# A change to a kernel

A Trainium2 kernel in Tile for eight cores. Each change is traced through the code before it is run; then its result is given, and at the end why.

## The inputs

From the reference program:

~~~python
kernel_name = 'mk_adaln_ffn_d1_seqx_r8_5de5d0'
~~~

The reference program's inputs, by name, type and shape, before any split over the cores:

~~~text
x: bfloat16 [32, 32, 256]
cond_2048: bfloat16 [32, 256]
L0_cond_ada_w: bfloat16 [256, 1536]
L0_cond_ada_b: bfloat16 [1536]
L0_cond_qkv_w: bfloat16 [256, 6144]
L0_cond_qkv_b: bfloat16 [6144]
L0_cond_out_w: bfloat16 [2048, 256]
L0_cond_out_b: bfloat16 [256]
L0_cond_ffn_w1: bfloat16 [256, 1024]
L0_cond_ffn_b1: bfloat16 [1024]
L0_cond_ffn_w2: bfloat16 [1024, 256]
L0_cond_ffn_b2: bfloat16 [256]
L0_ffn_w1: bfloat16 [1024, 256]
L0_ffn_g1: bfloat16 [256]
L0_ffn_w2: bfloat16 [1024, 256]
L0_ffn_g2: bfloat16 [256]
L0_ffn_w3: bfloat16 [256, 1024]
L0_ffn_g3: bfloat16 [1024]
~~~

## The kernel

This version passes the check below.

~~~python
from concourse import mybir
from concourse.libnrt import PhysicalAddress, get_dma_mask_from_physical
from concourse.replica_groups import logical_to_physical_core_id
BF = mybir.dt.bfloat16
F16 = mybir.dt.float16
F32 = mybir.dt.float32
ALU = mybir.AluOpType
ACT = mybir.ActivationFunctionType
AX = mybir.AxisListType
ENG = mybir.EngineType
CORES = ("core_a", "core_b", "hbm")
ATANH_HALF = 0.5493061443340549
MAGIC = 1536.0
GROUPS = [list(range(8))]
LN_TABLES = "natural_log_exp_and_others"
def input_shard_spec():
    return {
        "x": (CORES, None, None),
        "cond_2048": (CORES, None),
        "L0_ffn_w1": (CORES, None),
        "L0_ffn_w2": (CORES, None),
        "L0_ffn_w3": (None, CORES),
    }
def kernel(tc, ins, outs):
    nc = tc.nc
    with (
        tc.sbuf_pool(name="sb", bufs=1) as sb,
        tc.psum_pool(name="ps", bufs=1) as ps,
        tc.manual_schedule(engines={ENG.PE, ENG.DVE, ENG.Activation, ENG.Pool, ENG.SP}),
    ):
        body(tc, nc, ins, outs[0], sb, ps)
def body(tc, nc, ins, out, sb, ps):
    P = 128
    DH_SCALE = 128 ** -0.5
    V, A, G, T, SP = nc.vector, nc.scalar, nc.gpsimd, nc.tensor, nc.sync
    def flat(ap):
        return ap.rearrange("p a b -> p (a b)")
    def mm(n=512, dt=F32, name="mm"):
        return ps.tile([P, n], dt, name=name, tag="mm", bufs=6)
    x_t = sb.tile([P, 256], BF, name="x_t")
    SP.dma_start(out=x_t[:], in_=ins["x"].rearrange("b t d -> (b t) d"))
    cond = sb.tile([P, 256], BF, name="cond")
    SP.dma_start(out=cond[:], in_=ins["cond_2048"][:, :].unsqueeze(1).to_broadcast([4, 32, 256]))
    ada_w = sb.tile([P, 2, 1536], BF, name="ada_w")
    ada_src = ins["L0_cond_ada_w"].rearrange("(k p) n -> p k n", p=P)
    def load_ada(a, b):
        SP.dma_start(out=ada_w[:, :, a:b], in_=ada_src[:, :, a:b])
    load_ada(256, 512)
    load_ada(0, 256)
    qb = sb.tile([16, P], BF, name="qb")
    wqk = [sb.tile([P, 2, 2, 512], BF, name=f"wqk{g}") for g in range(4)]
    wv = [sb.tile([P, 2, 512], BF, name=f"wv{g}") for g in range(4)]
    qkv_src = ins["L0_cond_qkv_w"].rearrange("(k p) (j n) -> p k j n", p=P, j=3)
    wsh = sb.tile([P, 3, 256], BF, name="wsh")
    for g in range(4):
        for j in range(2):
            SP.dma_start(out=wqk[g][:, :, j, :], in_=qkv_src[:, :, j, g * 512:(g + 1) * 512])
            if g == 0 and j == 0:
                SP.dma_start(out=qb[:], in_=ins["L0_cond_qkv_b"][0:2048].rearrange("(r d) -> r d", d=P))
    for g in range(4):
        SP.dma_start(out=wv[g][:], in_=qkv_src[:, :, 2, g * 512:(g + 1) * 512])
    wo = [sb.tile([P, 4, 256], BF, name=f"wo{g}") for g in range(4)]
    wo_src = ins["L0_cond_out_w"].rearrange("(h p) n -> p h n", p=P)
    for g in range(4):
        if g == 3:
            load_ada(512, 768)
        SP.dma_start(out=wo[g][:], in_=wo_src[:, g * 4:(g + 1) * 4, :])
    SP.dma_start(out=wsh[:, 0, :], in_=ins["L0_ffn_w1"][:, :])
    SP.dma_start(out=wsh[:, 1, :], in_=ins["L0_ffn_w2"][:, :])
    SP.dma_start(out=wsh[:, 2, :].rearrange("p (a h) -> p a h", a=2), in_=ins["L0_ffn_w3"].rearrange("(a p) h -> p a h", p=P))
    load_ada(768, 1536)
    wf1 = sb.tile([P, 2, 1024], BF, name="wf1")
    wf2 = sb.tile([P, 8, 256], BF, name="wf2")
    gb = sb.tile([P, 2, 256], BF, name="gb")
    g3b = sb.tile([P, 1024], BF, name="g3b")
    SP.dma_start(out=wf1[:], in_=ins["L0_cond_ffn_w1"].rearrange("(k p) n -> p k n", p=P))
    def load_rest():
        SP.dma_start(out=wf2[:], in_=ins["L0_cond_ffn_w2"].rearrange("(k p) n -> p k n", p=P))
        SP.dma_start(out=gb[:, 0, :], in_=ins["L0_ffn_g1"][:].partition_broadcast(P))
        SP.dma_start(out=gb[:, 1, :], in_=ins["L0_ffn_g2"][:].partition_broadcast(P))
        SP.dma_start(out=g3b[:], in_=ins["L0_ffn_g3"][:].partition_broadcast(P))
    A.preload_act_table_set(LN_TABLES)
    rows = sb.tile([1, 1536 + 256 + 256 + 2048], BF, name="rows")
    adab, outb, b2r, vbr = (rows[:, a:b] for a, b in ((0, 1536), (1536, 1792), (1792, 2048), (2048, 4096)))
    G.dma_start(out=adab, in_=ins["L0_cond_ada_b"][:].unsqueeze(0))
    ident = sb.tile([P, P], BF, name="ident")
    V.memset(ident[:], 0.0)
    G.affine_select(out=ident[:], in_=ident[:], pattern=[[-1, P]], compare_op=ALU.not_equal, fill=1.0, base=0, channel_multiplier=1)
    junk_w = sb.tile([P, 512], BF, name="junk_w")
    V.memset(junk_w[:], 0.0)
    ones_row = sb.tile([1, P], BF, name="ones_row")
    V.memset(ones_row[:], 1.0)
    eps = sb.tile([P, 3], F32, name="eps")
    V.memset(eps[:, 0:1], 1e-6)
    V.memset(eps[:, 1:2], 1e-8)
    V.memset(eps[:, 2:3], 14.054527699)
    yall = sb.tile([P, 7, 256], BF, name="yall")
    mhalf = sb.tile([P, 1], F32, name="mhalf")
    V.memset(mhalf[:], -0.5)
    ones_mat = sb.tile([P, P], F32, name="ones_mat")
    V.memset(ones_mat[:], 1.0)
    G.dma_start(out=vbr, in_=ins["L0_cond_qkv_b"][4096:6144].unsqueeze(0))
    G.dma_start(out=outb, in_=ins["L0_cond_out_b"][:].unsqueeze(0))
    b1c = sb.tile([4, 2, P], BF, name="b1c")
    G.dma_start(out=b1c[:], in_=ins["L0_cond_ffn_b1"].rearrange("(c r d) -> r c d", c=2, d=P))
    G.dma_start(out=b2r, in_=ins["L0_cond_ffn_b2"][:].unsqueeze(0))
    ident16 = sb.tile([P, P], F16, name="ident16")
    G.tensor_copy(out=ident16[:], in_=ident[:])
    chunk_sel = sb.tile([4, 512], BF, name="chunk_sel")
    G.memset(chunk_sel[:], 1.0)
    G.affine_select(out=chunk_sel[:], in_=chunk_sel[:], pattern=[[1, 512]], compare_op=ALU.is_ge, fill=0.0, base=0, channel_multiplier=-P)
    G.affine_select(out=chunk_sel[:], in_=chunk_sel[:], pattern=[[-1, 512]], compare_op=ALU.is_ge, fill=0.0, base=P - 1, channel_multiplier=P)
    G.memset(yall[:], 0.0)
    neg_ident = sb.tile([P, P], BF, name="neg_ident")
    G.tensor_scalar(out=neg_ident[:], in0=ident[:], scalar1=-1.0, scalar2=None, op0=ALU.mult)
    junk_ps = ps.tile([P, 512], F32, name="junk_ps", tag="junk", bufs=1)
    def warm(n, cols=128):
        for _ in range(n):
            T.matmul(junk_ps[:, 0:cols], junk_w[:, 0:128], junk_w[:, 0:cols], start=True, stop=True)
    def ln_stats(src, tag):
        st = sb.tile([P, 6], F32, name=f"st{tag}")
        mv = sb.tile([P, 2], F32, name=f"mv{tag}")
        V.bn_stats(out=st[:], in_=src)
        V.bn_aggr(out=mv[:], in_=st[:])
        return mv
    def rsqrt(src, which, tag, bias=None):
        l = sb.tile([P, 1], F32, name=f"lnv{tag}")
        A.activation(out=l[:], in_=src, func=ACT.Ln, bias=eps[:, which:which + 1])
        r = sb.tile([P, 1], F32, name=f"rstd{tag}")
        if bias is None:
            A.activation(out=r[:], in_=l[:], func=ACT.Exp, scale=-0.5)
        else:
            A.activation(out=r[:], in_=l[:], func=ACT.Exp, scale=-0.5, bias=bias)
        return r
    def transposed(m, tag):
        tp = mm(256, BF, name=f"modps{tag}")
        for k in range(2):
            T.transpose(tp[:, k * P:(k + 1) * P], m[:, k * P:(k + 1) * P], ident[:])
        mT = sb.tile([P, 2, P], BF, name=f"modT{tag}")
        V.tensor_copy(out=flat(mT[:]), in_=tp[:])
        return mT
    warm(5, 512)
    cps = mm(256, BF, name="cps")
    for k in range(2):
        T.transpose(cps[:, k * P:(k + 1) * P], cond[:, k * P:(k + 1) * P], ident[:])
    condT = sb.tile([P, 2, P], BF, name="condT")
    A.copy(out=flat(condT[:]), in_=cps[:])
    mv1 = ln_stats(x_t[:], "1")
    rstd1 = rsqrt(mv1[:, 1:2], 0, "1")
    xc = sb.tile([P, 256], BF, name="xc")
    V.tensor_scalar(out=xc[:], in0=x_t[:], scalar1=mv1[:, 0:1], scalar2=None, op0=ALU.subtract)
    def ada_bias(a, b):
        pa = mm(b - a, name=f"adaps{a}")
        T.matmul(pa[:], ones_row[:], adab[:, a:b], start=True, stop=False)
        return pa
    def ada_main(pa, a, b):
        for k in range(2):
            T.matmul(pa[:], condT[:, k, :], ada_w[:, k, a:b], start=False, stop=(k == 1))
    def ada_part(a, b):
        pa = ada_bias(a, b)
        ada_main(pa, a, b)
        return pa
    scale1 = ada_bias(256, 512)
    shift1 = ada_bias(0, 256)
    warm(1)
    ada_main(scale1, 256, 512)
    ada_main(shift1, 0, 256)
    modt = sb.tile([P, 256], F32, name="modt1")
    V.scalar_tensor_tensor(out=modt[:], in0=scale1[:], scalar=1.0, in1=xc[:], op0=ALU.add, op1=ALU.mult)
    mod = sb.tile([P, 256], BF, name="mod1")
    V.scalar_tensor_tensor(out=mod[:], in0=modt[:], scalar=rstd1[:], in1=shift1[:], op0=ALU.mult, op1=ALU.add)
    warm(5)
    x1T = transposed(mod, "1")
    warm(2)
    bps = mm(16, BF, name="bps")
    T.transpose(bps[:], qb[:], ident[0:16, 0:16])
    qbT = sb.tile([P, 16], F32, name="qbT")
    A.copy(out=qbT[:], in_=bps[:])
    asum = sb.tile([P, 3], F32, name="asum")
    asq = sb.tile([P, 256], BF, name="asq")
    asum_all = sb.tile([P, 8, 3], F32, name="asum_all")
    q_sb = sb.tile([P, 16, P], BF, name="q_sb")
    k_sb = sb.tile([P, 16, P], BF, name="k_sb")
    v_sb = sb.tile([P, 16, P], BF, name="v_sb")
    aT = sb.tile([P, 16, P], BF, name="aT")
    S = {}
    e_in = sb.tile([P, 16, 32], F32, name="e_in")
    e_out = sb.tile([P, 16, 32], BF, name="e_out")
    p_sb = sb.tile([P, 16, 32], BF, name="p_sb")
    pT = sb.tile([P, 16, 32], BF, name="pT")
    smax = sb.tile([P, 16], F32, name="smax")
    ssum = sb.tile([P, 16], F32, name="ssum")
    rsum = sb.tile([P, 16], F32, name="rsum")
    def proj_qk(g):
        hs = slice(g * 4, (g + 1) * 4)
        for j, dst in enumerate((q_sb, k_sb)):
            pp = mm(name=f"qk{g}{j}")
            for h in range(4):
                for k in range(2):
                    T.matmul(pp[:, h * P:(h + 1) * P], wqk[g][:, k, j, h * P:(h + 1) * P], x1T[:, k, :], start=(k == 0), stop=(k == 1))
            if j == 0:
                V.tensor_tensor(
                    out=dst[:, hs, :], in0=pp[:].rearrange("p (h t) -> p h t", h=4),
                    in1=qbT[:, hs].unsqueeze(2).to_broadcast([P, 4, P]), op=ALU.add)
            else:
                A.copy(out=flat(dst[:, hs, :]), in_=pp[:])
    def scores(g):
        c = g // 2
        if g % 2 == 0:
            S[c] = mm(256, name=f"S{c}")
        for i in range(4):
            h = g * 4 + i
            for b in range(4):
                r = slice(b * 32, (b + 1) * 32)
                T.matmul(S[c][r, (h % 8) * 32:(h % 8) * 32 + 32], q_sb[:, h, r], k_sb[:, h, r], start=True, stop=True)
    def s_view(c):
        return S[c][:].rearrange("p (h s) -> p h s", h=8)
    def soft_max(c):
        hs = slice(c * 8, c * 8 + 8)
        V.tensor_reduce(out=smax[:, hs], in_=s_view(c), axis=AX.X, op=ALU.max)
    def exp_act(c):
        hs = slice(c * 8, c * 8 + 8)
        A.activation(out=flat(e_out[:, hs, :]), in_=flat(e_in[:, hs, :]), func=ACT.Exp, scale=DH_SCALE)
    def soft_exp(c, defer=False):
        hs = slice(c * 8, c * 8 + 8)
        V.tensor_tensor(out=e_in[:, hs, :], in0=s_view(c), in1=smax[:, hs].unsqueeze(2).to_broadcast([P, 8, 32]), op=ALU.subtract)
        if not defer:
            exp_act(c)
    def soft_sum(c):
        hs = slice(c * 8, c * 8 + 8)
        V.tensor_reduce(out=ssum[:, hs], in_=e_out[:, hs, :], axis=AX.X, op=ALU.add)
    def soft_rcp(c):
        hs = slice(c * 8, c * 8 + 8)
        V.reciprocal(out=rsum[:, hs], in_=ssum[:, hs])
    def soft_norm(c, eng):
        hs = slice(c * 8, c * 8 + 8)
        eng.tensor_tensor(out=p_sb[:, hs, :], in0=e_out[:, hs, :], in1=rsum[:, hs].unsqueeze(2).to_broadcast([P, 8, 32]), op=ALU.mult)
    def soft_t(c):
        hs = slice(c * 8, c * 8 + 8)
        V.transpose(out=flat(pT[:, hs, :]), in_=flat(p_sb[:, hs, :]))
    def proj_v(g):
        pv = mm(name=f"v{g}")
        T.matmul(pv[:], ones_row[:], vbr[:, g * 512:(g + 1) * 512], start=True, stop=False)
        for k in range(2):
            T.matmul(pv[:], x1T[:, k, :], wv[g][:, k, :], start=False, stop=(k == 1))
        A.copy(out=flat(v_sb[:, g * 4:(g + 1) * 4, :]), in_=pv[:])
    def attend(c):
        po = [mm(256, name=f"o{c}{b}") for b in range(4)]
        for i in range(8):
            h = c * 8 + i
            for b in range(4):
                r = slice(b * 32, (b + 1) * 32)
                T.matmul(po[b][:, i * 32:i * 32 + 32], v_sb[r, h, :], pT[r, h, :], start=True, stop=True)
        return po
    def evac(c, po, batches, eng):
        for b in batches:
            dst = aT[:, c * 8:c * 8 + 8, b * 32:(b + 1) * 32]
            src = po[b][:].rearrange("p (h t) -> p h t", h=8)
            (A.copy if eng is A else V.tensor_copy)(out=dst, in_=src)
    acc = ps.tile([P, 256], F32, name="acc", tag="acc", bufs=1)
    def out_proj(g):
        for h in range(g * 4, g * 4 + 4):
            T.matmul(acc[:], aT[:, h, :], wo[g][:, h % 4, :], start=False, stop=(h == 15))
    proj_qk(0)
    proj_qk(1)
    scores(0)
    proj_qk(2)
    scores(1)
    soft_max(0)
    proj_qk(3)
    soft_exp(0)
    scores(2)
    proj_v(0)
    scores(3)
    soft_sum(0)
    soft_max(1)
    soft_rcp(0)
    soft_exp(1)
    soft_norm(0, G)
    proj_v(1)
    soft_t(0)
    soft_sum(1)
    soft_rcp(1)
    proj_v(2)
    po0 = attend(0)
    evac(0, po0, (0, 1), A)
    proj_v(3)
    soft_norm(1, V)
    soft_t(1)
    evac(0, po0, (2, 3), V)
    T.matmul(acc[:], ones_row[:], outb, start=True, stop=False)
    ada = sb.tile([P, 1024], F32, name="ada")
    gate1, shift2, scale2p, gate2 = (ada[:, i * 256:(i + 1) * 256] for i in range(4))
    a1 = ada_part(512, 768)
    po1 = attend(1)
    evac(1, po1, (0, 1), A)
    evac(1, po1, (2, 3), V)
    out_proj(0)
    out_proj(1)
    A.copy(out=gate1, in_=a1[:])
    for i in range(3):
        A.activation(out=asq[:], in_=wsh[:, i, :], func=ACT.Abs, accum_out=asum[:, i:i + 1])
    with tc.collective(replica_groups=GROUPS, shared_outs=[asum_all[:]], sems=1) as cc:
        inc = cc.remote_dma_broadcast_einops(asum_all[:], asum[:], remote_sem=cc.sems[0], repeat="R p f -> S p R f")
        cc.wait_inc(cc.sems[0], inc, acquire=[asum_all[:]])
    G.memset(wf2[0:1, 0, 0:2], 0.0)
    load_rest()
    out_proj(2)
    out_proj(3)
    a2 = ada_part(768, 1280)
    A.copy(out=shift2, in_=a2[:, 0:256])
    A.activation(out=scale2p, in_=a2[:, 256:512], func=ACT.Copy, bias=1.0)
    a3 = ada_part(1280, 1536)
    xr = sb.tile([P, 256], F32, name="xr")
    V.tensor_tensor(out=xr[:], in0=acc[:], in1=gate1, op=ALU.mult)
    V.tensor_tensor(out=xr[:], in0=xr[:], in1=x_t[:], op=ALU.add)
    mv2 = ln_stats(xr[:], "2")
    rstd2 = rsqrt(mv2[:, 1:2], 0, "2")
    modt2 = sb.tile([P, 256], F32, name="modt2")
    V.scalar_tensor_tensor(out=modt2[:], in0=xr[:], scalar=mv2[:, 0:1], in1=scale2p, op0=ALU.subtract, op1=ALU.mult)
    mod2 = sb.tile([P, 256], BF, name="mod2")
    V.scalar_tensor_tensor(out=mod2[:], in0=modt2[:], scalar=rstd2[:], in1=shift2, op0=ALU.mult, op1=ALU.add)
    hps = [mm(name=f"h{half}") for half in range(2)]
    for half in range(2):
        T.matmul(hps[half][:], b1c[:, half, :], chunk_sel[:], start=True, stop=False)
    asumr = sb.tile([P, 3], F32, name="asumr")
    V.tensor_reduce(out=asumr[:], in_=asum_all[:].rearrange("p r f -> p f r"), axis=AX.X, op=ALU.add)
    V.tensor_copy(out=gate2, in_=a3[:])
    warm(2, 512)
    x2T = transposed(mod2, "2")
    tot = mm(3, name="tot")
    T.matmul(tot[:], ones_mat[:], asumr[:], start=True, stop=True)
    warm(2)
    A.preload_act_table_set("gelu_and_others")
    def ffn1(half):
        for i in range(4):
            m = half * 4 + i
            cols = slice(m * P, (m + 1) * P)
            o = hps[half][:, i * P:(i + 1) * P]
            for k in range(2):
                T.matmul(o, wf1[:, k, cols], x2T[:, k, :], start=False, stop=(i == 3 and k == 1))
    ffn1(0)
    ffn1(1)
    thr = sb.tile([P, 6], F32, name="thr")
    V.tensor_scalar(out=thr[:, 0:3], in0=tot[:], scalar1=ATANH_HALF / 262144.0, scalar2=ATANH_HALF * 1e-8, op0=ALU.mult, op1=ALU.add)
    V.tensor_scalar(out=thr[:, 3:6], in0=tot[:], scalar1=-ATANH_HALF / 262144.0, scalar2=-ATANH_HALF * 1e-8, op0=ALU.mult, op1=ALU.add)
    s3 = sb.tile([P, 3], F32, name="s3")
    V.tensor_scalar(out=s3[:], in0=tot[:], scalar1=1.0 / 262144.0, scalar2=None, op0=ALU.mult)
    tern = sb.tile([P, 768], BF, name="tern")
    tg = sb.tile([P, 3, 256], BF, name="tg")
    tl = sb.tile([P, 3, 256], BF, name="tl")
    def compare(i):
        V.tensor_scalar(out=tg[:, i, :], in0=wsh[:, i, :], scalar1=thr[:, i:i + 1], scalar2=None, op0=ALU.is_gt)
        V.tensor_scalar(out=tl[:, i, :], in0=wsh[:, i, :], scalar1=thr[:, 3 + i:4 + i], scalar2=None, op0=ALU.is_lt)
    def tern_t(dst, i):
        for k in range(2):
            o = dst[:, k * P:(k + 1) * P]
            T.matmul(o, tg[:, i, k * P:(k + 1) * P], ident[:], start=True, stop=False)
            T.matmul(o, tl[:, i, k * P:(k + 1) * P], neg_ident[:], start=False, stop=True)
    hT = sb.tile([P, 8, P], BF, name="hT")
    for half in range(2):
        A.activation(out=flat(hT[:, half * 4:half * 4 + 4, :]), in_=hps[half][:], func=ACT.Gelu)
    A.preload_act_table_set(LN_TABLES)
    lns = sb.tile([P, 6], F32, name="lns")
    A.activation(out=lns[:, 0:3], in_=s3[:], func=ACT.Ln, bias=1.0, scale=1.0)
    A.activation(out=lns[:, 3:6], in_=s3[:], func=ACT.Ln, bias=1.0, scale=-1.0)
    acc2 = ps.tile([P, 256], F32, name="acc2", tag="acc", bufs=1)
    T.matmul(acc2[:], ones_row[:], b2r, start=True, stop=False)
    def ffn2(half):
        for m in range(half * 4, half * 4 + 4):
            T.matmul(acc2[:], hT[:, m, :], wf2[:, m, :], start=False, stop=(m == 7))
    for i in range(3):
        compare(i)
    tps = mm(512, name="tps")
    for i in range(2):
        tern_t(tps[:, i * 256:(i + 1) * 256], i)
    ffn2(0)
    ffn2(1)
    tps2 = mm(256, name="tps2")
    tern_t(tps2[:], 2)
    V.tensor_copy(out=tern[:, 0:512], in_=tps[:])
    A.copy(out=tern[:, 512:768], in_=tps2[:])
    wt = sb.tile([P, 8, 512], BF, name="wt")
    w3t = sb.tile([P, 8, 256], BF, name="w3t")
    with tc.collective(replica_groups=GROUPS, shared_outs=[wt[:], w3t[:]], sems=2) as cc:
        inc = [cc.remote_dma_broadcast_einops(dst[:], src, remote_sem=sem, repeat="R p f -> S p R f")
               for dst, src, sem in ((wt, tern[:, 0:512], cc.sems[0]), (w3t, tern[:, 512:768], cc.sems[1]))]
        cc.wait_inc(cc.sems[0], inc[0], acquire=[wt[:]])
        cc.wait_inc(cc.sems[1], inc[1], acquire=[w3t[:]])
    kap = sb.tile([P, 3], F32, name="kap")
    G.tensor_tensor(out=kap[:], in0=lns[:, 0:3], in1=lns[:, 3:6], op=ALU.subtract)
    G.tensor_scalar(out=kap[:], in0=kap[:], scalar1=0.5 / 127.0 / 127e4, scalar2=None, op0=ALU.mult)
    x3 = sb.tile([P, 256], F32, name="x3")
    V.tensor_tensor(out=x3[:], in0=acc2[:], in1=gate2, op=ALU.mult)
    V.tensor_tensor(out=x3[:], in0=x3[:], in1=xr[:], op=ALU.add)
    warm(11, 512)
    junk = sb.tile([P, 256], F32, name="junk")
    ss = sb.tile([P, 1], F32, name="ss")
    A.activation(out=junk[:], in_=x3[:], func=ACT.Square, scale=1.0 / 16.0, accum_out=ss[:])
    ex = rsqrt(ss[:], 1, "x", bias=eps[:, 2:3])
    A.preload_act_table_set("silu_and_others")
    xg = sb.tile([P, 2, 256], F32, name="xg")
    M12 = sb.tile([P, 2], F32, name="M12")
    G.tensor_tensor(out=xg[:, 1, :], in0=x3[:], in1=gb[:, 1, :], op=ALU.mult)
    V.tensor_tensor(out=xg[:, 0, :], in0=x3[:], in1=gb[:, 0, :], op=ALU.mult)
    for i in range(2):
        V.tensor_reduce(out=M12[:, i:i + 1], in_=xg[:, i, :], axis=AX.X, op=ALU.max, apply_absolute_value=True)
    rM12 = sb.tile([P, 2], F32, name="rM12")
    V.reciprocal(out=rM12[:], in_=M12[:])
    c12 = sb.tile([P, 2], F32, name="c12")
    V.tensor_scalar(out=c12[:], in0=rM12[:], scalar1=127.0, scalar2=ex[:], op0=ALU.mult, op1=ALU.min)
    qx = sb.tile([P, 2, 256], F16, name="qx")
    qT = sb.tile([P, 4, P], BF, name="qT")
    r12 = sb.tile([P, 2], F32, name="r12")
    qps = [mm(256, F16, name=f"qps{i}") for i in range(2)]
    for i in range(2):
        V.tensor_scalar(out=qx[:, i, :], in0=xg[:, i, :], scalar1=c12[:, i:i + 1], scalar2=MAGIC, op0=ALU.mult, op1=ALU.add)
        for k in range(2):
            T.transpose(qps[i][:, k * P:(k + 1) * P], qx[:, i, k * P:(k + 1) * P], ident16[:])
    A.activation(out=flat(qT[:, 0:2, :]), in_=qps[0][:], func=ACT.Copy, bias=-MAGIC)
    V.tensor_scalar(out=flat(qT[:, 2:4, :]), in0=qps[1][:], scalar1=-MAGIC, scalar2=None, op0=ALU.add)
    V.tensor_scalar(out=r12[:], in0=M12[:], scalar1=ex[:], scalar2=127.0, op0=ALU.mult, op1=ALU.max)
    V.tensor_tensor(out=r12[:], in0=r12[:], in1=kap[:, 0:2], op=ALU.mult)
    gp = {}
    for half in range(2):
        for i in range(2):
            gp[i, half] = mm(name=f"glu{i}{half}")
            for k in range(2):
                T.matmul(gp[i, half][:], qT[:, i * 2 + k, :], wt[:, half * 4:half * 4 + 4, i * 256 + k * P:i * 256 + (k + 1) * P], start=(k == 0), stop=(k == 1))
    warm(14, 512)
    sl = sb.tile([P, 1024], F32, name="sl")
    hh = sb.tile([P, 1024], BF, name="hh")
    hg = sb.tile([P, 1024], BF, name="hg")
    junk2 = sb.tile([P, 1024], BF, name="junk2")
    ss3 = sb.tile([P, 2], F32, name="ss3")
    M3 = sb.tile([P, 1], F32, name="M3")
    er2 = sb.tile([P, 1], F32, name="er2")
    V.tensor_tensor(out=er2[:], in0=r12[:, 1:2], in1=r12[:, 1:2], op=ALU.mult)
    V.reciprocal(out=er2[:], in_=er2[:])
    V.tensor_scalar(out=er2[:], in0=er2[:], scalar1=1e-8 / 127e4 ** 2, scalar2=None, op0=ALU.mult)
    half_cols = [slice(0, 512), slice(512, 1024)]
    for half, cs in enumerate(half_cols):
        A.activation(out=sl[:, cs], in_=gp[0, half][:], func=ACT.Silu, scale=r12[:, 0:1])
    for half, cs in enumerate(half_cols):
        V.tensor_tensor(out=hh[:, cs], in0=gp[1, half][:], in1=sl[:, cs], op=ALU.mult)
        A.activation(out=junk2[:, cs], in_=hh[:, cs], func=ACT.Square, scale=1.0 / 32.0 / 127e4, accum_out=ss3[:, half:half + 1])
        V.tensor_tensor(out=hg[:, cs], in0=hh[:, cs], in1=g3b[:, cs], op=ALU.mult)
    V.tensor_reduce(out=M3[:], in_=hg[:], axis=AX.X, op=ALU.max, apply_absolute_value=True)
    st3 = sb.tile([P, 1], F32, name="st3")
    G.tensor_scalar(out=st3[:], in0=ss3[:, 0:1], scalar1=ss3[:, 1:2], scalar2=er2[:], op0=ALU.add, op1=ALU.add)
    e3 = sb.tile([P, 1], F32, name="e3")
    G.tensor_tensor(out=e3[:], in0=st3[:], in1=mhalf[:], op=ALU.pow)
    rm3 = sb.tile([P, 1], F32, name="rm3")
    V.reciprocal(out=rm3[:], in_=M3[:])
    c3 = sb.tile([P, 1], F32, name="c3")
    V.tensor_scalar(out=c3[:], in0=rm3[:], scalar1=127.0, scalar2=e3[:], op0=ALU.mult, op1=ALU.min)
    q3 = sb.tile([P, 1024], F16, name="q3")
    q3T = sb.tile([P, 8, P], BF, name="q3T")
    tps3 = []
    for half, cs in enumerate(half_cols):
        V.tensor_scalar(out=q3[:, cs], in0=hg[:, cs], scalar1=c3[:], scalar2=MAGIC, op0=ALU.mult, op1=ALU.add)
        tps3.append([mm(256, F16, name=f"q3ps{half}{j}") for j in range(2)])
        for i in range(4):
            m = half * 4 + i
            T.transpose(tps3[half][i // 2][:, (i % 2) * P:(i % 2 + 1) * P], q3[:, m * P:(m + 1) * P], ident16[:])
    for half in range(2):
        V.tensor_scalar(out=flat(q3T[:, half * 4:half * 4 + 2, :]), in0=tps3[half][0][:], scalar1=-MAGIC, scalar2=None, op0=ALU.add)
        A.activation(out=flat(q3T[:, half * 4 + 2:half * 4 + 4, :]), in_=tps3[half][1][:], func=ACT.Copy, bias=-MAGIC)
    r3 = sb.tile([P, 1], F32, name="r3")
    V.tensor_scalar(out=r3[:], in0=M3[:], scalar1=e3[:], scalar2=127.0, op0=ALU.mult, op1=ALU.max)
    V.tensor_tensor(out=r3[:], in0=r3[:], in1=kap[:, 2:3], op=ALU.mult)
    y = sb.tile([P, 256], BF, name="y")
    for cs in (slice(0, P), slice(P, 256)):
        acc3 = mm(P, name=f"acc3{cs.start}")
        for m in range(8):
            T.matmul(acc3[:], q3T[:, m, :], w3t[:, m, cs], start=(m == 0), stop=(m == 7))
        V.scalar_tensor_tensor(out=y[:, cs], in0=acc3[:], scalar=r3[:], in1=x_t[:, cs], op0=ALU.mult, op1=ALU.add)
    out_v = out.rearrange("(r a) b f -> (a b) r f", r=8)
    with tc.collective(replica_groups=GROUPS, shared_outs=[yall[:]], sems=1) as cc:
        for arm in tc.SwitchCoreId([ENG.Pool]):
            rank = arm.logical % 8
            root = arm.logical - rank
            def phys(r):
                return logical_to_physical_core_id(root + r, arm.node_id_4)
            dst = PhysicalAddress.from_phys(phys(0), node_id=arm.node_id_4)
            if rank:
                for cs in (slice(0, P), slice(P, 256)):
                    cc.remote_dma(
                        yall[:, rank - 1, cs], y[:, cs], remote_sem=cc.sems[0], pid=dst.pnc, routing_id=dst.rid,
                        dma_engine_mask=get_dma_mask_from_physical(arm.pa.phys, dst.phys))
            else:
                cc.wait_entry_barrier(synchronizes=[yall[:]])
                inc = 2 * sum(get_dma_mask_from_physical(phys(r), phys(0)).bit_count() for r in range(1, 8))
                cc.wait_inc(cc.sems[0], inc, acquire=[yall[:]])
    SP.dma_start(out=out_v[:, 0, :], in_=y[:])
    SP.dma_start(out=out_v[:, 1:8, :], in_=yall[:])
~~~

## The check

Each version is built for the chip and then run in the instruction-level simulator with its race detector on. The run must end, and the outputs must be finite and agree with the reference within bounds. A version can fail by a data race, a semaphore race, a deadlock, NaN or inf, wrong values, a read of memory that it has not written, or a refusal by the build. The simulator fills memory that was never written with NaN and refuses most reads of bytes that still belong to an earlier tile. Tile gives a tile its slot at its first write; tiles of one tag take their slots in the order in which the code first writes them, while other ready work may be reordered; a deadlock over slots is found when the kernel is built.

## Change 1, to the kernel above

~~~diff
--- before.py
+++ after.py
@@ -1,3 +1,4 @@
+from contextlib import ExitStack
 from concourse import mybir
 from concourse.libnrt import PhysicalAddress, get_dma_mask_from_physical
 from concourse.replica_groups import logical_to_physical_core_id
@@ -26,10 +27,11 @@
     with (
         tc.sbuf_pool(name="sb", bufs=1) as sb,
         tc.psum_pool(name="ps", bufs=1) as ps,
+        ExitStack() as wstack,
         tc.manual_schedule(engines={ENG.PE, ENG.DVE, ENG.Activation, ENG.Pool, ENG.SP}),
     ):
-        body(tc, nc, ins, outs[0], sb, ps)
-def body(tc, nc, ins, out, sb, ps):
+        body(tc, nc, ins, outs[0], sb, ps, wstack)
+def body(tc, nc, ins, out, sb, ps, wstack):
     P = 128
     DH_SCALE = 128 ** -0.5
     V, A, G, T, SP = nc.vector, nc.scalar, nc.gpsimd, nc.tensor, nc.sync
@@ -80,16 +82,18 @@
         SP.dma_start(out=gb[:, 1, :], in_=ins["L0_ffn_g2"][:].partition_broadcast(P))
         SP.dma_start(out=g3b[:], in_=ins["L0_ffn_g3"][:].partition_broadcast(P))
     A.preload_act_table_set(LN_TABLES)
-    rows = sb.tile([1, 1536 + 256 + 256 + 2048], BF, name="rows")
-    adab, outb, b2r, vbr = (rows[:, a:b] for a, b in ((0, 1536), (1536, 1792), (1792, 2048), (2048, 4096)))
+    rows = sb.tile([1, 1536 + 256 + 256], BF, name="rows")
+    adab, outb, b2r = (rows[:, a:b] for a, b in ((0, 1536), (1536, 1792), (1792, 2048)))
+    vb = sb.tile([P, 512], BF, name="vb")
     G.dma_start(out=adab, in_=ins["L0_cond_ada_b"][:].unsqueeze(0))
     ident = sb.tile([P, P], BF, name="ident")
     V.memset(ident[:], 0.0)
     G.affine_select(out=ident[:], in_=ident[:], pattern=[[-1, P]], compare_op=ALU.not_equal, fill=1.0, base=0, channel_multiplier=1)
     junk_w = sb.tile([P, 512], BF, name="junk_w")
     V.memset(junk_w[:], 0.0)
-    ones_row = sb.tile([1, P], BF, name="ones_row")
-    V.memset(ones_row[:], 1.0)
+    ones_bf = sb.tile([P, P], BF, name="ones_bf")
+    V.memset(ones_bf[:], 1.0)
+    ones_row = ones_bf[0:1, :]
     eps = sb.tile([P, 3], F32, name="eps")
     V.memset(eps[:, 0:1], 1e-6)
     V.memset(eps[:, 1:2], 1e-8)
@@ -99,7 +103,7 @@
     V.memset(mhalf[:], -0.5)
     ones_mat = sb.tile([P, P], F32, name="ones_mat")
     V.memset(ones_mat[:], 1.0)
-    G.dma_start(out=vbr, in_=ins["L0_cond_qkv_b"][4096:6144].unsqueeze(0))
+    G.dma_start(out=vb[0:128:32, :], in_=ins["L0_cond_qkv_b"][4096:6144].rearrange("(g n) -> g n", g=4))
     G.dma_start(out=outb, in_=ins["L0_cond_out_b"][:].unsqueeze(0))
     b1c = sb.tile([4, 2, P], BF, name="b1c")
     G.dma_start(out=b1c[:], in_=ins["L0_cond_ffn_b1"].rearrange("(c r d) -> r c d", c=2, d=P))
@@ -151,7 +155,7 @@
     V.tensor_scalar(out=xc[:], in0=x_t[:], scalar1=mv1[:, 0:1], scalar2=None, op0=ALU.subtract)
     def ada_bias(a, b):
         pa = mm(b - a, name=f"adaps{a}")
-        T.matmul(pa[:], ones_row[:], adab[:, a:b], start=True, stop=False)
+        T.matmul(pa[:], ones_row, adab[:, a:b], start=True, stop=False)
         return pa
     def ada_main(pa, a, b):
         for k in range(2):
@@ -162,14 +166,13 @@
         return pa
     scale1 = ada_bias(256, 512)
     shift1 = ada_bias(0, 256)
-    warm(1)
     ada_main(scale1, 256, 512)
     ada_main(shift1, 0, 256)
     modt = sb.tile([P, 256], F32, name="modt1")
     V.scalar_tensor_tensor(out=modt[:], in0=scale1[:], scalar=1.0, in1=xc[:], op0=ALU.add, op1=ALU.mult)
     mod = sb.tile([P, 256], BF, name="mod1")
     V.scalar_tensor_tensor(out=mod[:], in0=modt[:], scalar=rstd1[:], in1=shift1[:], op0=ALU.mult, op1=ALU.add)
-    warm(5)
+    warm(6)
     x1T = transposed(mod, "1")
     warm(2)
     bps = mm(16, BF, name="bps")
@@ -238,12 +241,17 @@
     def soft_t(c):
         hs = slice(c * 8, c * 8 + 8)
         V.transpose(out=flat(pT[:, hs, :]), in_=flat(p_sb[:, hs, :]))
-    def proj_v(g):
-        pv = mm(name=f"v{g}")
-        T.matmul(pv[:], ones_row[:], vbr[:, g * 512:(g + 1) * 512], start=True, stop=False)
-        for k in range(2):
-            T.matmul(pv[:], x1T[:, k, :], wv[g][:, k, :], start=False, stop=(k == 1))
-        A.copy(out=flat(v_sb[:, g * 4:(g + 1) * 4, :]), in_=pv[:])
+    pv = {}
+    def v_bias(gs):
+        for g in gs:
+            pv[g] = mm(name=f"v{g}")
+        for g in gs:
+            T.matmul(pv[g][:], ones_bf[32 * g:32 * g + 1, :], vb[32 * g:32 * g + 1, :], start=True, stop=False)
+    def v_main(g, ks=(0, 1)):
+        for k in ks:
+            T.matmul(pv[g][:], x1T[:, k, :], wv[g][:, k, :], start=False, stop=(k == 1))
+    def v_evac(g):
+        A.copy(out=flat(v_sb[:, g * 4:(g + 1) * 4, :]), in_=pv[g][:])
     def attend(c):
         po = [mm(256, name=f"o{c}{b}") for b in range(4)]
         for i in range(8):
@@ -270,33 +278,40 @@
     proj_qk(3)
     soft_exp(0)
     scores(2)
-    proj_v(0)
+    v_bias((0, 1))
+    v_main(0, (0,))
     scores(3)
+    v_main(0, (1,))
+    v_evac(0)
+    soft_max(1)
     soft_sum(0)
-    soft_max(1)
+    soft_exp(1)
     soft_rcp(0)
-    soft_exp(1)
     soft_norm(0, G)
-    proj_v(1)
+    v_main(1)
+    v_evac(1)
+    v_bias((2, 3))
+    v_main(2)
+    v_evac(2)
+    soft_sum(1)
     soft_t(0)
-    soft_sum(1)
     soft_rcp(1)
-    proj_v(2)
+    v_main(3)
     po0 = attend(0)
+    v_evac(3)
+    soft_norm(1, V)
     evac(0, po0, (0, 1), A)
-    proj_v(3)
-    soft_norm(1, V)
     soft_t(1)
     evac(0, po0, (2, 3), V)
-    T.matmul(acc[:], ones_row[:], outb, start=True, stop=False)
+    T.matmul(acc[:], ones_row, outb, start=True, stop=False)
     ada = sb.tile([P, 1024], F32, name="ada")
     gate1, shift2, scale2p, gate2 = (ada[:, i * 256:(i + 1) * 256] for i in range(4))
-    a1 = ada_part(512, 768)
     po1 = attend(1)
     evac(1, po1, (0, 1), A)
     evac(1, po1, (2, 3), V)
     out_proj(0)
     out_proj(1)
+    a1 = ada_part(512, 768)
     A.copy(out=gate1, in_=a1[:])
     for i in range(3):
         A.activation(out=asq[:], in_=wsh[:, i, :], func=ACT.Abs, accum_out=asum[:, i:i + 1])
@@ -314,22 +329,39 @@
     xr = sb.tile([P, 256], F32, name="xr")
     V.tensor_tensor(out=xr[:], in0=acc[:], in1=gate1, op=ALU.mult)
     V.tensor_tensor(out=xr[:], in0=xr[:], in1=x_t[:], op=ALU.add)
-    mv2 = ln_stats(xr[:], "2")
+    asumr = sb.tile([P, 3], F32, name="asumr")
+    st2 = sb.tile([P, 6], F32, name="st2")
+    mv2 = sb.tile([P, 2], F32, name="mv2")
+    V.bn_stats(out=st2[:], in_=xr[:])
+    V.tensor_reduce(out=asumr[:], in_=asum_all[:].rearrange("p r f -> p f r"), axis=AX.X, op=ALU.add)
+    V.bn_aggr(out=mv2[:], in_=st2[:])
+    tot = mm(3, name="tot")
+    T.matmul(tot[:], ones_mat[:], asumr[:], start=True, stop=True)
+    thr = sb.tile([P, 6], F32, name="thr")
+    s3 = sb.tile([P, 3], F32, name="s3")
     rstd2 = rsqrt(mv2[:, 1:2], 0, "2")
     modt2 = sb.tile([P, 256], F32, name="modt2")
     V.scalar_tensor_tensor(out=modt2[:], in0=xr[:], scalar=mv2[:, 0:1], in1=scale2p, op0=ALU.subtract, op1=ALU.mult)
+    V.tensor_scalar(out=thr[:, 0:3], in0=tot[:], scalar1=ATANH_HALF / 262144.0, scalar2=ATANH_HALF * 1e-8, op0=ALU.mult, op1=ALU.add)
+    V.tensor_scalar(out=thr[:, 3:6], in0=tot[:], scalar1=-ATANH_HALF / 262144.0, scalar2=-ATANH_HALF * 1e-8, op0=ALU.mult, op1=ALU.add)
+    tg = sb.tile([P, 3, 256], BF, name="tg")
+    tl = sb.tile([P, 3, 256], BF, name="tl")
+    def compare(i):
+        V.tensor_scalar(out=tg[:, i, :], in0=wsh[:, i, :], scalar1=thr[:, i:i + 1], scalar2=None, op0=ALU.is_gt)
+        V.tensor_scalar(out=tl[:, i, :], in0=wsh[:, i, :], scalar1=thr[:, 3 + i:4 + i], scalar2=None, op0=ALU.is_lt)
+    def tern_t(dst, i):
+        for k in range(2):
+            o = dst[:, k * P:(k + 1) * P]
+            T.matmul(o, tg[:, i, k * P:(k + 1) * P], ident[:], start=True, stop=False)
+            T.matmul(o, tl[:, i, k * P:(k + 1) * P], neg_ident[:], start=False, stop=True)
     mod2 = sb.tile([P, 256], BF, name="mod2")
     V.scalar_tensor_tensor(out=mod2[:], in0=modt2[:], scalar=rstd2[:], in1=shift2, op0=ALU.mult, op1=ALU.add)
     hps = [mm(name=f"h{half}") for half in range(2)]
     for half in range(2):
         T.matmul(hps[half][:], b1c[:, half, :], chunk_sel[:], start=True, stop=False)
-    asumr = sb.tile([P, 3], F32, name="asumr")
-    V.tensor_reduce(out=asumr[:], in_=asum_all[:].rearrange("p r f -> p f r"), axis=AX.X, op=ALU.add)
-    V.tensor_copy(out=gate2, in_=a3[:])
+    compare(0)
     warm(2, 512)
     x2T = transposed(mod2, "2")
-    tot = mm(3, name="tot")
-    T.matmul(tot[:], ones_mat[:], asumr[:], start=True, stop=True)
     warm(2)
     A.preload_act_table_set("gelu_and_others")
     def ffn1(half):
@@ -341,22 +373,6 @@
                 T.matmul(o, wf1[:, k, cols], x2T[:, k, :], start=False, stop=(i == 3 and k == 1))
     ffn1(0)
     ffn1(1)
-    thr = sb.tile([P, 6], F32, name="thr")
-    V.tensor_scalar(out=thr[:, 0:3], in0=tot[:], scalar1=ATANH_HALF / 262144.0, scalar2=ATANH_HALF * 1e-8, op0=ALU.mult, op1=ALU.add)
-    V.tensor_scalar(out=thr[:, 3:6], in0=tot[:], scalar1=-ATANH_HALF / 262144.0, scalar2=-ATANH_HALF * 1e-8, op0=ALU.mult, op1=ALU.add)
-    s3 = sb.tile([P, 3], F32, name="s3")
-    V.tensor_scalar(out=s3[:], in0=tot[:], scalar1=1.0 / 262144.0, scalar2=None, op0=ALU.mult)
-    tern = sb.tile([P, 768], BF, name="tern")
-    tg = sb.tile([P, 3, 256], BF, name="tg")
-    tl = sb.tile([P, 3, 256], BF, name="tl")
-    def compare(i):
-        V.tensor_scalar(out=tg[:, i, :], in0=wsh[:, i, :], scalar1=thr[:, i:i + 1], scalar2=None, op0=ALU.is_gt)
-        V.tensor_scalar(out=tl[:, i, :], in0=wsh[:, i, :], scalar1=thr[:, 3 + i:4 + i], scalar2=None, op0=ALU.is_lt)
-    def tern_t(dst, i):
-        for k in range(2):
-            o = dst[:, k * P:(k + 1) * P]
-            T.matmul(o, tg[:, i, k * P:(k + 1) * P], ident[:], start=True, stop=False)
-            T.matmul(o, tl[:, i, k * P:(k + 1) * P], neg_ident[:], start=False, stop=True)
     hT = sb.tile([P, 8, P], BF, name="hT")
     for half in range(2):
         A.activation(out=flat(hT[:, half * 4:half * 4 + 4, :]), in_=hps[half][:], func=ACT.Gelu)
@@ -365,28 +381,31 @@
     A.activation(out=lns[:, 0:3], in_=s3[:], func=ACT.Ln, bias=1.0, scale=1.0)
     A.activation(out=lns[:, 3:6], in_=s3[:], func=ACT.Ln, bias=1.0, scale=-1.0)
     acc2 = ps.tile([P, 256], F32, name="acc2", tag="acc", bufs=1)
-    T.matmul(acc2[:], ones_row[:], b2r, start=True, stop=False)
+    T.matmul(acc2[:], ones_row, b2r, start=True, stop=False)
     def ffn2(half):
         for m in range(half * 4, half * 4 + 4):
             T.matmul(acc2[:], hT[:, m, :], wf2[:, m, :], start=False, stop=(m == 7))
-    for i in range(3):
-        compare(i)
-    tps = mm(512, name="tps")
-    for i in range(2):
-        tern_t(tps[:, i * 256:(i + 1) * 256], i)
+    compare(1)
+    compare(2)
+    V.tensor_scalar(out=s3[:], in0=tot[:], scalar1=1.0 / 262144.0, scalar2=None, op0=ALU.mult)
+    V.tensor_copy(out=gate2, in_=a3[:])
+    terns = [sb.tile([P, 256], BF, name=f"tern{i}") for i in range(3)]
+    wt = [sb.tile([P, 8, 256], BF, name=f"wt{i}") for i in range(3)]
+    tps = [mm(256, name=f"tps{i}") for i in range(3)]
+    tern_t(tps[0], 0)
+    V.tensor_copy(out=terns[0][:], in_=tps[0][:])
     ffn2(0)
     ffn2(1)
-    tps2 = mm(256, name="tps2")
-    tern_t(tps2[:], 2)
-    V.tensor_copy(out=tern[:, 0:512], in_=tps[:])
-    A.copy(out=tern[:, 512:768], in_=tps2[:])
-    wt = sb.tile([P, 8, 512], BF, name="wt")
-    w3t = sb.tile([P, 8, 256], BF, name="w3t")
-    with tc.collective(replica_groups=GROUPS, shared_outs=[wt[:], w3t[:]], sems=2) as cc:
-        inc = [cc.remote_dma_broadcast_einops(dst[:], src, remote_sem=sem, repeat="R p f -> S p R f")
-               for dst, src, sem in ((wt, tern[:, 0:512], cc.sems[0]), (w3t, tern[:, 512:768], cc.sems[1]))]
-        cc.wait_inc(cc.sems[0], inc[0], acquire=[wt[:]])
-        cc.wait_inc(cc.sems[1], inc[1], acquire=[w3t[:]])
+    tern_t(tps[1], 1)
+    V.tensor_copy(out=terns[1][:], in_=tps[1][:])
+    tern_t(tps[2], 2)
+    A.copy(out=terns[2][:], in_=tps[2][:])
+    cc = wstack.enter_context(tc.collective(replica_groups=GROUPS, shared_outs=[w[:] for w in wt], sems=3))
+    def gather_w(i):
+        inc = cc.remote_dma_broadcast_einops(wt[i][:], terns[i][:], remote_sem=cc.sems[i], repeat="R p f -> S p R f")
+        cc.wait_inc(cc.sems[i], inc, acquire=[wt[i][:]])
+    gather_w(0)
+    gather_w(1)
     kap = sb.tile([P, 3], F32, name="kap")
     G.tensor_tensor(out=kap[:], in0=lns[:, 0:3], in1=lns[:, 3:6], op=ALU.subtract)
     G.tensor_scalar(out=kap[:], in0=kap[:], scalar1=0.5 / 127.0 / 127e4, scalar2=None, op0=ALU.mult)
@@ -402,23 +421,35 @@
     xg = sb.tile([P, 2, 256], F32, name="xg")
     M12 = sb.tile([P, 2], F32, name="M12")
     G.tensor_tensor(out=xg[:, 1, :], in0=x3[:], in1=gb[:, 1, :], op=ALU.mult)
+    gather_w(2)
+    wstack.close()
     V.tensor_tensor(out=xg[:, 0, :], in0=x3[:], in1=gb[:, 0, :], op=ALU.mult)
-    for i in range(2):
-        V.tensor_reduce(out=M12[:, i:i + 1], in_=xg[:, i, :], axis=AX.X, op=ALU.max, apply_absolute_value=True)
     rM12 = sb.tile([P, 2], F32, name="rM12")
-    V.reciprocal(out=rM12[:], in_=M12[:])
     c12 = sb.tile([P, 2], F32, name="c12")
-    V.tensor_scalar(out=c12[:], in0=rM12[:], scalar1=127.0, scalar2=ex[:], op0=ALU.mult, op1=ALU.min)
     qx = sb.tile([P, 2, 256], F16, name="qx")
-    qT = sb.tile([P, 4, P], BF, name="qT")
+    qT = [sb.tile([P, 2, P], BF, name=f"qT{i}") for i in range(2)]
     r12 = sb.tile([P, 2], F32, name="r12")
     qps = [mm(256, F16, name=f"qps{i}") for i in range(2)]
-    for i in range(2):
+    def q_max(i):
+        V.tensor_reduce(out=M12[:, i:i + 1], in_=xg[:, i, :], axis=AX.X, op=ALU.max, apply_absolute_value=True)
+    def q_rcp(i):
+        V.reciprocal(out=rM12[:, i:i + 1], in_=M12[:, i:i + 1])
+    def q_c(i):
+        V.tensor_scalar(out=c12[:, i:i + 1], in0=rM12[:, i:i + 1], scalar1=127.0, scalar2=ex[:], op0=ALU.mult, op1=ALU.min)
+    def q_x(i):
         V.tensor_scalar(out=qx[:, i, :], in0=xg[:, i, :], scalar1=c12[:, i:i + 1], scalar2=MAGIC, op0=ALU.mult, op1=ALU.add)
         for k in range(2):
             T.transpose(qps[i][:, k * P:(k + 1) * P], qx[:, i, k * P:(k + 1) * P], ident16[:])
-    A.activation(out=flat(qT[:, 0:2, :]), in_=qps[0][:], func=ACT.Copy, bias=-MAGIC)
-    V.tensor_scalar(out=flat(qT[:, 2:4, :]), in0=qps[1][:], scalar1=-MAGIC, scalar2=None, op0=ALU.add)
+    q_max(0)
+    q_rcp(0)
+    q_max(1)
+    q_c(0)
+    q_rcp(1)
+    q_x(0)
+    q_c(1)
+    V.tensor_scalar(out=flat(qT[0][:]), in0=qps[0][:], scalar1=-MAGIC, scalar2=None, op0=ALU.add)
+    q_x(1)
+    A.activation(out=flat(qT[1][:]), in_=qps[1][:], func=ACT.Copy, bias=-MAGIC)
     V.tensor_scalar(out=r12[:], in0=M12[:], scalar1=ex[:], scalar2=127.0, op0=ALU.mult, op1=ALU.max)
     V.tensor_tensor(out=r12[:], in0=r12[:], in1=kap[:, 0:2], op=ALU.mult)
     gp = {}
@@ -426,7 +457,7 @@
         for i in range(2):
             gp[i, half] = mm(name=f"glu{i}{half}")
             for k in range(2):
-                T.matmul(gp[i, half][:], qT[:, i * 2 + k, :], wt[:, half * 4:half * 4 + 4, i * 256 + k * P:i * 256 + (k + 1) * P], start=(k == 0), stop=(k == 1))
+                T.matmul(gp[i, half][:], qT[i][:, k, :], wt[i][:, half * 4:half * 4 + 4, k * P:(k + 1) * P], start=(k == 0), stop=(k == 1))
     warm(14, 512)
     sl = sb.tile([P, 1024], F32, name="sl")
     hh = sb.tile([P, 1024], BF, name="hh")
@@ -473,7 +504,7 @@
     for cs in (slice(0, P), slice(P, 256)):
         acc3 = mm(P, name=f"acc3{cs.start}")
         for m in range(8):
-            T.matmul(acc3[:], q3T[:, m, :], w3t[:, m, cs], start=(m == 0), stop=(m == 7))
+            T.matmul(acc3[:], q3T[:, m, :], wt[2][:, m, cs], start=(m == 0), stop=(m == 7))
         V.scalar_tensor_tensor(out=y[:, cs], in0=acc3[:], scalar=r3[:], in1=x_t[:, cs], op0=ALU.mult, op1=ALU.add)
     out_v = out.rearrange("(r a) b f -> (a b) r f", r=8)
     with tc.collective(replica_groups=GROUPS, shared_outs=[yall[:]], sems=1) as cc:
~~~

### Trace

1. Hunks in order.
 - Imports and `kernel`: an `ExitStack` named `wstack`, handed to `body`.
 - `rows` shrinks to 2048 columns; a new `vb` [128,512] holds the V bias; `ones_row` becomes a view of `ones_bf`.
 - The V bias DMA writes partitions 0, 32, 64 and 96 of `vb`.
 - `warm` counts change.
 - `proj_v` splits into `v_bias`, `v_main` and `v_evac`; the attention order changes; `a1` moves after `out_proj(1)`.
 - `asumr`, `tot`, `thr` and `compare(0)` move earlier; `s3` is declared earlier and written later.
 - `tern` becomes `terns[0..2]`, `wt`/`w3t` become `wt[0..2]`, `tps` becomes three tiles, with three semaphores in a collective closed by hand.
 - `qT` becomes two tiles, and the quantisation chain is split per `i`.
 - The final matmuls read `wt[2]`.

2. V bias operands. The write is `G.dma_start(out=vb[0:128:32, :], ...)`: four rows of 512. The source 4096:6144 has 2048 values, viewed [4,512]. The matmul for g uses `ones_bf[32 * g:32 * g + 1, :]` against `vb[32 * g:32 * g + 1, :]`: K=1, both operands at the same start partition, 0/32/64/96, which are the row starts that the Trainium skill's tensor engine page names. `ones_bf` is fully memset. Rows of `vb` outside those four are never read. Does the stepped partition dim matter? It is dim 0 of a DMA, from which the DGE takes the partition. Group g reads columns g*512 onwards of the old row, so the values match.

3. Row tiles and banks. `v_bias((0, 1))` issues row tiles 0 and 32, which may overlap. They write `pv[0]` and `pv[1]`, two live `mm` tiles and so two banks. `v_bias((2, 3))` is alike. The later `v_main` matmuls use all 128 rows, including the row group of the bias, and matmuls start and complete in program order. Each bank's group starts with `start=True` and covers all 512 columns. This closes.

4. `mm` slots, six of them. First-write order from the start: cps 0, scale1 1, shift1 2, modps1 3, bps 4, qk00 5, qk01 6, qk10 7, qk11 8, S0 9, qk20 10, qk21 11, qk30 12, qk31 13, S1 14, v0 15, v1 16, v2 17, v3 18, o00–o03 19–22, o10–o13 23–26, a1 27, a2 28, a3 29, tot 30, h0 31, h1 32, modps2 33, tps0–2 34–36. Tile n finds a slot once tile n−6 and all before it are freed.
 - For v0 that is S0, freed by the subtraction in `soft_exp(0)`, which precedes it and needs only earlier PE work.
 - For v1, v2 and v3 they are qk20, qk21 and qk30, all evacuated from earlier PE work.
 - For o01 it is S1, freed by `soft_exp(1)`; on VectorE it stands behind `soft_max(1)` and `soft_sum(0)`, which need `scores(3)` and `exp_act(0)`, all earlier.
 - For o02 and o03 it is the v0 and v1 evacuations; for o10 and o11 the v2 and v3 evacuations, whose `v_main` calls stand before `attend(0)`.
 - For a1 it is o02, freed by `evac(0, po0, (2, 3), V)`, after `soft_t(1)`, which needs no later PE work.
 - For tps1 that is a3, freed by the `gate2` copy, which VectorE meets before the `terns[0]` copy. For tps2 it is tot, last read by the `s3` line, also ahead.
 No cycle over slots follows from this list.

5. Attention data. `attend(0)` reads `v_sb` heads 0–7, written by `v_evac(0)` and `v_evac(1)`, and `pT` heads 0–7, written by `soft_t(0)`. `attend(1)` reads heads 8–15, from `v_evac(2)`, `v_evac(3)` and `soft_t(1)`. All stand before their readers. `out_proj(0)` follows the `start=True` bias matmul on `acc`.

6. Threshold chain. `asumr` is reduced from `asum_all`, whose `wait_inc` with `acquire` stands above. `tot` is written by `T.matmul(tot[:], ones_mat[:], asumr[:], ...)`, then `thr[:, 0:3]` and `thr[:, 3:6]` are written from `tot`. `compare(0)` reads `thr` columns 0 and 3 after that. Closed for `thr`.

7. `s3`. Who writes it before its first read? The early hunk adds `s3 = sb.tile([P, 3], F32, name="s3")`, followed by `rsqrt`, `modt2` and the two `thr` lines; none writes `s3`. The hunk after `ffn1(1)` deletes `V.tensor_scalar(out=s3[:], in0=tot[:], scalar1=1.0 / 262144.0, ...)`, which stood above the Gelu loop. The unchanged lines then read it: `A.activation(out=lns[:, 0:3], in_=s3[:], func=ACT.Ln, bias=1.0, scale=1.0)` and its twin for `lns[:, 3:6]`. The re-added write stands after `acc2`, `def ffn2`, `compare(1)` and `compare(2)`. In traced order the two reads come first and the only write of `s3` comes after them.

8. Can scheduling repair that order? Dependencies come from the access history of a tile: at the time of the two Ln reads, `s3` has no writer, so no read-after-write edge exists. The later `tensor_scalar` gets at most a write-after-read edge, which pushes it further behind the reads. The tile takes its slot at its first write, so at the reads it has none. The read therefore names memory never written under that name, on every core and every schedule. Were the bytes delivered, they would be NaN, flowing into `lns`, `kap`, `r12` and `r3`; but the unwritten read itself comes first.

9. Weight gathers. `terns[i]` are each copied before `gather_w(i)`; `wt[i]` is [128,8,256], matching eight cores of 256 columns. `cc.sems[i]` is distinct per gather, and each wait uses its own `inc`. `gather_w(2)` and `wstack.close()` stand before the GLU matmuls and the `wt[2]` reads. `G.tensor_tensor` on `xg[:, 1, :]` lies inside the open collective but touches none of the shared tiles.

10. Indices of the split. The old column `i * 256 + k * P` of `wt` becomes `wt[i]` column `k * P`; `qT[i][:, k, :]` replaces `qT[:, i * 2 + k, :]`. In `q_c(i)`, `rM12` column i is written by `q_rcp(i)` first, and `M12` by `q_max(i)`. `r12` reads both `M12` columns after `q_max(1)`. The arithmetic of the 127 and MAGIC steps is unchanged.

11. Weighing. Slots, row tiles, gathers and the split quantisation close. Step 7 does not: the move of the `s3` write below its two Ln readers is certain on every schedule. The forecast is a read of a tile that nothing has written, found at the first `lns` activation. A NaN in the outputs or a builder complaint over the slotless tile is the alternative form of the same fault.

Verdict before the run: it reads memory that it has not written, or goes out of bounds (chance of passing: 3 in 100).

### Result

The version read memory that it had not written, or went out of bounds.

~~~text
concourse.bass_interp.WorkerFailure: Worker process crashed during simulation: 1 (exit code 1), 2 (exit code 1), 3 (exit code 1), 4 (exit code 1), 5 (exit code 1), 6 (exit code 1), 7 (exit code 1), 8 (exit code 1)
Worker 1 raised RuntimeError: Attempt to read data for sbuf tensor s3_569 (id: 70) accessed memory that's uninitialized
(The other workers' errors are in this exception's `raised`, and on stderr.)
~~~

## Trying a fix

Step 7 found this fault. The unwritten sbuf tensor s3_569 (id 70) that Worker 1 reports is s3, read by the first lns activation before its only write. The same program crashed workers 1 to 8. The write has to return above the Gelu loop, where tot is ready.

~~~diff
--- before.py
+++ after.py
@@ -374,4 +374,5 @@
     ffn1(0)
     ffn1(1)
+    V.tensor_scalar(out=s3[:], in0=tot[:], scalar1=1.0 / 262144.0, scalar2=None, op0=ALU.mult)
     hT = sb.tile([P, 8, P], BF, name="hT")
     for half in range(2):
@@ -388,5 +389,4 @@
     compare(1)
     compare(2)
-    V.tensor_scalar(out=s3[:], in0=tot[:], scalar1=1.0 / 262144.0, scalar2=None, op0=ALU.mult)
     V.tensor_copy(out=gate2, in_=a3[:])
     terns = [sb.tile([P, 256], BF, name=f"tern{i}") for i in range(3)]
~~~

Both Ln reads now follow the write of s3, so each gets a true dependency. VectorE meets the write after compare(0) and the modps2 copy, and it needs only tot. The slot of tot is freed earlier than before, so tps2 stays safe. The run had already passed the V bias. What remains open is the hand-closed collective with three semaphores and the split quantisation, which no simulated worker reached; both read as closed. Chance of passing: 88 in 100.

The patched version passed the check.

The pass confirms that both `Ln` reads now find `s3` written; the patched version was not run on a chip. The patch cures the fault. It gives up only the later place of the `s3` line: VectorE again meets it before `compare(1)` and `compare(2)`. The rest of the change is kept, and the printed code shows no other tile in need of the same repair. No run tested a single hunk alone. The message does not show how far the other engines had come at the crash, so the try's statement that no simulated worker had reached the collective is an inference.

## Why change 1 failed

A tile must be written, in the code, before an activation such as these `Ln` ones reads it. The rule comes from the message and from how dependencies are recorded as the code is traced: a read takes a read-after-write edge only from writes above it. Before the change, the `s3` line stood after `ffn1(1)`, above both activations. A chip would be harmed too: `lns` feeds `kap`, which scales `r12` and `r3`, so leftover SBUF bytes would set the result (not run).

The trace in hindsight. Steps 7 and 8 decided it and hold. A recount of step 4 agrees with its numbers: a1 is tile 27 and o02 is 21; tps1 is 35 and a3 is 29; tps2 is 36 and tot is 30. The patched version's pass bears out steps 3, 4 and 9: slots in the build, banks and gathers in the simulator. There the `s3` line is still the last read of tot, only earlier. The message settles step 11's alternative: the refusal came at the read in the simulator, not at the build. All eight workers crashed; only the error of worker 1 is printed.

To carry over. When a change splits a tile's allocation from its write and moves the write, check that the write still stands in the code above every read of that tile, unchanged lines included.
